# A change to a kernel

A Trainium2 kernel in Tile for eight cores. Each change is traced through the code before it is run; then its result is given, and at the end why.

## The inputs

From the reference program:

~~~python
kernel_name = 'mk_prb_d1_jaxref_r8_18aa20'
~~~

The reference program's inputs, by name, type and shape, before any split over the cores:

~~~text
L0_attn_x: bfloat16 [2, 1024, 256]
L0_attn_wq_down: bfloat16 [256, 192]
L0_attn_wq_nope: bfloat16 [192, 2048]
L0_attn_wq_rope: bfloat16 [192, 1024]
L0_attn_wkv_down: bfloat16 [256, 64]
L0_attn_wv_up: bfloat16 [64, 3072]
L0_attn_wk_nope: bfloat16 [64, 2048]
L0_attn_wk_rope: bfloat16 [64, 1024]
L0_attn_wo: bfloat16 [3072, 256]
L0_ffn_gate_w: bfloat16 [32, 256]
L0_ffn_w_gate_proj: bfloat16 [32, 96, 256]
L0_ffn_w_up_proj: bfloat16 [32, 96, 256]
L0_ffn_w_down_proj: bfloat16 [32, 256, 96]
~~~

## The kernel

This version passes the check below.

~~~python
import numpy as np
import ml_dtypes
import concourse.bass as bass
import concourse.tile as tile
from concourse import mybir
from concourse.kernels.custom_comms.mesh import tile_mesh_allgather_device, tile_mesh_alltoall_device
BF = mybir.dt.bfloat16
F32 = mybir.dt.float32
ACT = mybir.ActivationFunctionType
ALU = mybir.AluOpType
AX = mybir.AxisListType
ET = mybir.EngineType
G4 = ("core_b", "hbm")
CORES = [list(range(8))]
def input_shard_spec():
    return {
        "L0_attn_x": ("core_a", None, None),
        "L0_attn_wq_nope": (None, G4),
        "L0_attn_wq_rope": (None, G4),
        "L0_attn_wv_up": (None, G4),
        "L0_attn_wk_nope": (None, G4),
        "L0_attn_wk_rope": (None, G4),
        "L0_attn_wo": (G4, None),
        "L0_ffn_w_gate_proj": (G4, None, None),
        "L0_ffn_w_up_proj": (G4, None, None),
        "L0_ffn_w_down_proj": (G4, None, None),
    }
def _tables():
    inv = 1.0 / 10000.0 ** (np.arange(0, 64, 2, dtype=np.float32) / np.float32(64))
    fr = np.outer(np.arange(1024, dtype=np.float32), inv).astype(np.float32)
    c = np.cos(fr).T
    s = np.sin(fr).T
    cos = np.concatenate([c, c, c, c], 0)
    sin = np.concatenate([-s, s, -s, s], 0)
    return cos.astype(ml_dtypes.bfloat16), sin.astype(ml_dtypes.bfloat16)
def _consts():
    k = np.zeros((128, 288), np.float32)
    k[:, 0:128] = np.eye(128)
    k[:, 128:256] = 0.25 * np.eye(128)
    for r in range(8):
        for p in range(16):
            k[r * 16 + p, 256 + (r // 4) * 16 + p] = 1.0
    return k.astype(ml_dtypes.bfloat16)
def kernel(tc, ins, outs):
    nc = tc.nc
    out = outs[0]
    x = ins["L0_attn_x"]
    SCALE = 1.0 / 192.0**0.5
    RLO, RHI = 1e-30, 1e25
    cos_np, sin_np = _tables()
    cos_d = nc.inline_tensor(cos_np, name="ropecos")
    sin_d = nc.inline_tensor(sin_np, name="ropesin")
    k_d = nc.inline_tensor(_consts(), name="kconsts")
    with (
        tc.tile_pool(name="cst", bufs=1) as cp,
        tc.tile_pool(name="wrk", bufs=3) as wp,
        tc.tile_pool(name="pss", bufs=2, space=bass.MemoryType.PSUM) as psS,
        tc.tile_pool(name="psa", bufs=2, space=bass.MemoryType.PSUM) as psA,
        tc.tile_pool(name="psb", bufs=2, space=bass.MemoryType.PSUM) as psB,
        nc.allow_non_contiguous_dma(reason="weight layouts"),
    ):
        def big():
            return psS.tile([128, 1024], F32, name="s")
        def pa(dt=F32):
            return psA.tile([128, 512 if dt == F32 else 1024], dt, name="a")
        def pb(dt=F32):
            return psB.tile([128, 512 if dt == F32 else 1024], dt, name="b")
        xs = cp.tile([128, 8, 256], BF, name="xs")
        xv = x[0].rearrange("(j p) c -> p j c", p=128)
        nc.sync.dma_start(out=xs[:, 0:4, :], in_=xv[:, 0:4, :])
        nc.sync.dma_start(out=xs[:, 4:8, :], in_=xv[:, 4:8, :])
        kc = cp.tile([128, 288], BF, name="kc")
        nc.scalar.dma_start(out=kc[:], in_=k_d[:, :])
        ident = kc[:, 0:128]
        qident = kc[:, 128:256]
        sel = kc[:, 256:288]
        wqd = cp.tile([128, 2, 192], BF, name="wqd")
        nc.scalar.dma_start(out=wqd[:], in_=ins["L0_attn_wq_down"].rearrange("(h c) r -> c h r", c=128))
        wkn = cp.tile([64, 512], BF, name="wkn")
        nc.gpsimd.dma_start(out=wkn[:], in_=ins["L0_attn_wk_nope"][:, :])
        gw = cp.tile([32, 256], BF, name="gw")
        nc.gpsimd.dma_start(out=gw[:], in_=ins["L0_ffn_gate_w"][:, :])
        wqn = cp.tile([96, 2, 512], BF, name="wqn")
        nc.scalar.dma_start(out=wqn[:], in_=ins["L0_attn_wq_nope"].rearrange("(h r) n -> r h n", r=96))
        wg = cp.tile([128, 6, 256], BF, name="wg")
        wu = cp.tile([128, 6, 256], BF, name="wu")
        nc.sync.dma_start(out=wg[:], in_=ins["L0_ffn_w_gate_proj"].rearrange("e i c -> (e i) c").rearrange("(p k) c -> p k c", k=6))
        wqr = cp.tile([96, 2, 256], BF, name="wqr")
        nc.sync.dma_start(out=wqr[:], in_=ins["L0_attn_wq_rope"].rearrange("(h r) n -> r h n", r=96))
        wkvd = cp.tile([128, 2, 2, 64], BF, name="wkvd")
        nc.sync.dma_start(out=wkvd[:, :, 0, :], in_=ins["L0_attn_wkv_down"].rearrange("(h c) r -> c h r", c=128))
        wkr = cp.tile([64, 256], BF, name="wkr")
        nc.gpsimd.dma_start(out=wkr[:], in_=ins["L0_attn_wk_rope"][:, :])
        nc.sync.dma_start(out=wu[:], in_=ins["L0_ffn_w_up_proj"].rearrange("e i c -> (e i) c").rearrange("(p k) c -> p k c", k=6))
        cosT = cp.tile([128, 1024], BF, name="cosT")
        sinT = cp.tile([128, 1024], BF, name="sinT")
        nc.sync.dma_start(out=cosT[:], in_=cos_d[:, :])
        nc.sync.dma_start(out=sinT[:], in_=sin_d[:, :])
        wd = cp.tile([128, 2, 8, 96], BF, name="wd")
        for hh in range(2):
            nc.sync.dma_start(out=wd[:, hh, :, :], in_=ins["L0_ffn_w_down_proj"][:, hh * 128:(hh + 1) * 128, :].rearrange("e c i -> c e i"))
        wvu = cp.tile([64, 768], BF, name="wvu")
        nc.gpsimd.dma_start(out=wvu[:], in_=ins["L0_attn_wv_up"][:, :])
        wo = cp.tile([96, 8, 256], BF, name="wo")
        nc.sync.dma_start(out=wo[:], in_=ins["L0_attn_wo"].rearrange("(n d) c -> d n c", d=96))
        eps = cp.tile([128, 8], F32, name="eps")
        nc.gpsimd.memset(eps[:], 1e-5)
        mhalf = cp.tile([128, 8], F32, name="mhalf")
        nc.gpsimd.memset(mhalf[:], -0.5)
        va = cp.tile([128, 8, 65], BF, name="va")
        nc.gpsimd.memset(va[:, :, 64:65], 1.0)
        pid = nc.vector.partition_id()
        loc0 = nc.vector.snap((pid % 4) * 8)
        st = cp.tile([128, 8, 6], F32, name="st")
        mv = cp.tile([128, 8, 2], F32, name="mv")
        rstd = cp.tile([128, 8], F32, name="rstd")
        nbias = cp.tile([128, 8], F32, name="nbias")
        xn = cp.tile([128, 8, 256], BF, name="xn")
        xnT = cp.tile([128, 2, 1024], BF, name="xnT")
        wqdT = cp.tile([96, 2, 256], BF, name="wqdT")
        gwT = cp.tile([128, 2, 32], BF, name="gwT")
        wknT = cp.tile([128, 4, 64], BF, name="wknT")
        chT = cp.tile([128, 4, 256], BF, name="chT")
        bq = cp.tile([128, 2, 2, 2, 64], BF, name="bq")
        wqrP = cp.tile([128, 2, 256], BF, name="wqrP")
        wkrP = cp.tile([64, 4, 2, 32], BF, name="wkrP")
        wkrS = cp.tile([64, 2, 2, 32], BF, name="wkrS")
        wqrS = cp.tile([128, 2, 128], BF, name="wqrS")
        wgT = cp.tile([128, 6, 2, 2, 128], BF, name="wgT")
        wgTf = wgT[:].rearrange("p a b k e -> p (a b k) e")
        wdT = cp.tile([128, 6, 256], BF, name="wdT")
        wvT = cp.tile([96, 2, 4, 64], BF, name="wvT")
        wvo = cp.tile([128, 2, 256], BF, name="wvo")
        latT = cp.tile([128, 1024], BF, name="latT")
        KT = cp.tile([128, 4, 1024], BF, name="KT")
        QT = cp.tile([128, 4, 1024], BF, name="QT")
        hT = cp.tile([128, 6, 1024], BF, name="hT")
        wexp = cp.tile([128, 1024], BF, name="wexp")
        vcopy = lambda o, i: nc.vector.tensor_copy(out=o, in_=i)
        acopy = lambda o, i: nc.scalar.copy(o, i)
        with tc.manual_schedule(engines={ET.PE, ET.Activation, ET.Pool, ET.DVE}):
            def bn(j):
                nc.vector.bn_stats(out=st[:, j, :], in_=xs[:, j, :])
            def ag(j):
                nc.vector.bn_aggr(out=mv[:, j, :], in_=st[:, j, :])
            def rs_(hf):
                sl = slice(4 * hf, 4 * hf + 4)
                nc.gpsimd.tensor_tensor(out=rstd[:, sl], in0=mv[:, sl, 1], in1=eps[:, sl], op=ALU.add)
                nc.gpsimd.tensor_tensor(out=rstd[:, sl], in0=rstd[:, sl], in1=mhalf[:, sl], op=ALU.pow)
            def xtrans(hf, ev):
                pt = pa(BF)
                for ch in range(2):
                    for jj in range(4):
                        nc.tensor.transpose(pt[:, ch * 512 + jj * 128: ch * 512 + (jj + 1) * 128], xn[:, 4 * hf + jj, ch * 128:(ch + 1) * 128], ident)
                ev(xnT[:, :, hf * 512:(hf + 1) * 512], pt[:].rearrange("p (a b) -> p a b", a=2))
            blocks = [(w, ch, k) for k in range(6) for w in range(2) for ch in range(2)]
            def wtrans(n0, ev):
                pt = pb(BF)
                for n in range(8):
                    w, ch, k = blocks[n0 + n]
                    nc.tensor.transpose(pt[:, n * 128:(n + 1) * 128], (wg, wu)[w][:, k, ch * 128:(ch + 1) * 128], ident)
                ev(wgTf[:, n0:n0 + 8, :], pt[:].rearrange("p (a b) -> p a b", a=8))
            def wdtrans(k0, nk, ev):
                pt = pb(BF)
                for k in range(nk):
                    for hh in range(2):
                        nc.tensor.transpose(pt[:, k * 256 + hh * 128:k * 256 + (hh + 1) * 128], wd[:, hh, :, :].rearrange("p e (i k) -> p (e i) k", k=6)[:, :, k0 + k], ident)
                ev(wdT[:, k0:k0 + nk, :], pt[:, 0:nk * 256].rearrange("p (a b) -> p a b", a=nk))
            junk = cp.tile([128, 512], BF, name="junk")
            nc.vector.memset(junk[:], 0.0)
            pj = big()
            for i in range(9):
                nc.tensor.matmul(pj[:, 0:512], junk[:, 0:128], junk[:], start=True, stop=True)
            bn(0)
            bn(1)
            for j in range(2, 8):
                ag(j - 2)
                bn(j)
                if j == 5:
                    rs_(0)
            ag(6)
            ag(7)
            rs_(1)
            nc.gpsimd.tensor_copy(out=wkvd[:, :, 1, :], in_=wkvd[:, :, 0, :])
            for j in range(2):
                wv_ = wkr[:].rearrange("p (h f j) -> p h f j", h=4, j=2)[:, :, :, j]
                nc.gpsimd.tensor_copy(out=wkrP[:, :, j, :], in_=wv_)
                nc.gpsimd.tensor_copy(out=wkrS[:, :, 1 - j, :], in_=wv_[:, 0:2, :])
            ptw = pb(BF)
            for ch in range(2):
                for q in range(2):
                    nc.tensor.transpose(ptw[0:96, (q * 2 + ch) * 128:(q * 2 + ch + 1) * 128], wqd[:, ch, q * 96:(q + 1) * 96], ident)
            acopy(wqdT[:].rearrange("p a b -> p (a b)"), ptw[0:96, 0:512])
            ptn = pa(BF)
            for h in range(4):
                nc.tensor.transpose(ptn[:, h * 64: (h + 1) * 64], wkn[:, h * 128:(h + 1) * 128], ident[0:64, 0:64])
            for ch in range(2):
                nc.tensor.transpose(ptn[:, 256 + ch * 32: 256 + ch * 32 + 32], gw[:, ch * 128:(ch + 1) * 128], ident[0:32, 0:32])
            acopy(wknT[:].rearrange("p a b -> p (a b)"), ptn[:, 0:256])
            acopy(gwT[:].rearrange("p a b -> p (a b)"), ptn[:, 256:320])
            for hf in range(2):
                for j in range(4 * hf, 4 * hf + 4):
                    nc.vector.tensor_scalar(xn[:, j, :], xs[:, j, :], mv[:, j, 0:1], rstd[:, j:j + 1], ALU.subtract, ALU.mult)
            pc = big()
            for h in range(4):
                for q in range(2):
                    nc.tensor.matmul(pc[:, h * 256:(h + 1) * 256], wqn[:, q, h * 128:(h + 1) * 128], wqdT[:, q, :], start=q == 0, stop=q == 1)
            acopy(chT[:], pc[:].rearrange("p (a b) -> p a b", a=4))
            xtrans(0, acopy)
            xtrans(1, vcopy)
            pr = pb()
            for ch in range(2):
                for q in range(2):
                    nc.tensor.matmul(pr[:, ch * 256:(ch + 1) * 256], wqdT[:, q, ch * 128:(ch + 1) * 128], wqr[:, q, :], start=q == 0, stop=q == 1)
            for j in range(2):
                acopy(wqrP[:].rearrange("p a (h j f) -> p (a h) j f", h=4, j=2)[:, :, j, :],
                      pr[:].rearrange("p (ah f j) -> p ah f j", ah=8, j=2)[:, :, :, j])
                vcopy(wqrS[:].rearrange("p a (h j f) -> p a h j f", h=2, j=2)[:, :, :, 1 - j, :],
                      pr[:].rearrange("p (a h f j) -> p a h f j", a=2, h=4, j=2)[:, :, 0:2, :, j])
        with tc.manual_schedule(engines={ET.Pool}):
            pb_ = pa()
            for h in range(4):
                for ch in range(2):
                    o = ch * 256 + (h // 2) * 128 + (1 - h % 2) * 64
                    nc.tensor.matmul(pb_[:, o:o + 64], chT[:, h, ch * 128:(ch + 1) * 128], wknT[:, h, :], start=True, stop=True)
            def unit(u):
                J, k = 1 - u // 6, u % 6
                js = slice(J * 512, (J + 1) * 512)
                pg = pa()
                pu = pb()
                for ch in range(2):
                    nc.tensor.matmul(pg[:], wgT[:, k, 0, ch, :], xnT[:, ch, js], start=ch == 0, stop=ch == 1)
                for ch in range(2):
                    nc.tensor.matmul(pu[:], wgT[:, k, 1, ch, :], xnT[:, ch, js], start=ch == 0, stop=ch == 1)
                th = wp.tile([128, 512], F32, name="th", bufs=3)
                sg = wp.tile([128, 512], BF, name="sg", bufs=3)
                uw = wp.tile([128, 512], BF, name="uw", bufs=8)
                nc.scalar.activation(th[:], pg[:], ACT.Tanh, scale=0.5)
                nc.vector.scalar_tensor_tensor(out=sg[:], in0=th[:], scalar=1.0, in1=pg[:], op0=ALU.add, op1=ALU.mult)
                nc.vector.tensor_tensor(out=uw[:], in0=pu[:], in1=sg[:], op=ALU.mult)
                (nc.vector if u > 9 else nc.gpsimd).tensor_tensor(out=hT[:, k, js], in0=uw[:], in1=wexp[:, js], op=ALU.mult)
            pk = big()
            pl = pa()
            for J in range(2):
                for ch in range(2):
                    nc.tensor.matmul(pk[:, J * 512:(J + 1) * 512], wkvd[:, ch, :, :].rearrange("p a b -> p (a b)"), xnT[:, ch, J * 512:(J + 1) * 512], start=ch == 0, stop=ch == 1)
            for j in range(8):
                for ch in range(2):
                    nc.tensor.matmul(pl[:, j * 32:(j + 1) * 32], xnT[:, ch, j * 128:(j + 1) * 128], gwT[:, ch, :], start=ch == 0, stop=ch == 1)
            wtrans(0, acopy)
            lg = cp.tile([128, 8, 32], F32, name="lg")
            vcopy(lg[:].rearrange("p a b -> p (a b)"), pl[:, 0:256])
            acopy(latT[:], pk[:])
            acopy(bq[:].rearrange("p a b c d -> p (a b c d)"), pb_[:])
            ropes = {}
            def rope_start(which, pair, t2eng=None):
                pp = big()
                for J in range(2):
                    o = pp[:, J * 512:(J + 1) * 512]
                    if which == "k":
                        nc.tensor.matmul(o, wkrP[:, 2 * pair:2 * pair + 2, :, :].rearrange("p a b c -> p (a b c)"), latT[0:64, J * 512:(J + 1) * 512], start=True, stop=True)
                    else:
                        for ch in range(2):
                            nc.tensor.matmul(o, wqrP[:, ch, pair * 128:(pair + 1) * 128], xnT[:, ch, J * 512:(J + 1) * 512], start=ch == 0, stop=ch == 1)
                raw = wp.tile([128, 1024], BF, name="raw")
                acopy(raw[:], pp[:])
                sw = wp.tile([128, 1024], BF, name="sw")
                for a in range(4 if pair else 0):
                    b = a ^ 1
                    nc.sync.dma_start(out=sw[b * 32:(b + 1) * 32, :], in_=raw[a * 32:(a + 1) * 32, :])
                t2 = wp.tile([128, 1024], BF, name="t2")
                ropes[which, pair] = (raw, sw, t2)
            def rope_sw(which):
                pp = big()
                for J in range(2):
                    o = pp[:, J * 512:(J + 1) * 512]
                    if which == "k":
                        nc.tensor.matmul(o, wkrS[:].rearrange("p a b c -> p (a b c)"), latT[0:64, J * 512:(J + 1) * 512], start=True, stop=True)
                    else:
                        for ch in range(2):
                            nc.tensor.matmul(o, wqrS[:, ch, :], xnT[:, ch, J * 512:(J + 1) * 512], start=ch == 0, stop=ch == 1)
                raw, sw, t2 = ropes[which, 0]
                ropes[which, 0] = (raw, pp, t2)
            def rope_t2(which, pair, eng):
                raw, sw, t2 = ropes[which, pair]
                eng.tensor_tensor(out=t2[:], in0=sw[:], in1=sinT[:], op=ALU.mult)
            def rope_mul(which, pair):
                raw, sw, t2 = ropes[which, pair]
                t1 = wp.tile([128, 1024], BF, name="t1")
                nc.vector.tensor_tensor(out=t1[:], in0=raw[:], in1=cosT[:], op=ALU.mult)
                ropes[which, pair] = (t1, sw, t2)
            def rope_end(which, pair):
                dst = KT if which == "k" else QT
                t1, sw, t2 = ropes[which, pair]
                for q in range(2):
                    s = slice(q * 64, (q + 1) * 64)
                    nc.vector.tensor_tensor(out=dst[s, 2 * pair + q, :], in0=t1[s, :], in1=t2[s, :], op=ALU.add)
            def qabs(pair):
                pp = big()
                for J in range(2):
                    for ch in range(2):
                        nc.tensor.matmul(pp[:, J * 512:(J + 1) * 512], bq[:, ch, pair, :, :].rearrange("p a b -> p (a b)"), xnT[:, ch, J * 512:(J + 1) * 512], start=ch == 0, stop=ch == 1)
                acopy(QT[64:128, 2 * pair, :], pp[64:128, :])
                acopy(QT[0:64, 2 * pair + 1, :], pp[0:64, :])
            def latcopy(h, eng):
                lo = 64 if h % 2 == 0 else 0
                eng.tensor_copy(out=KT[lo:lo + 64, h, :], in_=latT[lo:lo + 64, :])
            top = cp.tile([128, 8, 8], F32, name="top")
            for j in range(8):
                nc.vector.max(out=top[:, j, :], in_=lg[:, j, :])
            lgl = cp.tile([128, 8, 8], F32, name="lgl")
            vcopy(lgl[:], lg[:, :, bass.ds(loc0, 8)])
            dt_ = cp.tile([128, 8, 16], F32, name="dt_")
            mx = top[:, :, 0:1].broadcast_to([128, 8, 8])
            nc.vector.tensor_tensor(out=dt_[:, :, 0:8], in0=top[:], in1=mx, op=ALU.subtract)
            nc.vector.tensor_tensor(out=dt_[:, :, 8:16], in0=lgl[:], in1=mx, op=ALU.subtract)
            ex = cp.tile([128, 8, 16], F32, name="ex")
            nc.scalar.activation(ex[:], dt_[:], ACT.Exp)
            rope_start("q", 0)
            rope_sw("q")
            msk = cp.tile([128, 8, 8], F32, name="msk")
            nc.vector.tensor_tensor(out=msk[:], in0=lgl[:], in1=top[:, :, 7:8].broadcast_to([128, 8, 8]), op=ALU.is_ge)
            latcopy(0, nc.vector)
            sm = cp.tile([128, 8], F32, name="sm")
            nc.vector.tensor_reduce(out=sm[:], in_=ex[:, :, 0:8], axis=AX.X, op=ALU.add)
            nc.vector.tensor_tensor(out=msk[:], in0=msk[:], in1=ex[:, :, 8:16], op=ALU.mult)
            nc.vector.reciprocal(out=sm[:], in_=sm[:])
            latcopy(1, nc.gpsimd)
            latcopy(2, nc.gpsimd)
            latcopy(3, nc.gpsimd)
            nc.vector.scalar_tensor_tensor(out=msk[:], in0=msk[:], scalar=0.5, in1=sm[:].unsqueeze(2).broadcast_to([128, 8, 8]), op0=ALU.mult, op1=ALU.mult)
            wrep = cp.tile([128, 64, 16], BF, name="wrep")
            vcopy(wrep[:], msk[:].rearrange("p a b -> p (a b)").unsqueeze(2).broadcast_to([128, 64, 16]))
            wtrans(8, acopy)
            rope_t2("q", 0, nc.vector)
            rope_mul("q", 0)
            rope_start("k", 0)
            pt = pa(BF)
            for j in range(8):
                nc.tensor.transpose(pt[:, j * 128:(j + 1) * 128], wrep[:, j * 8:(j + 1) * 8, :].rearrange("p a b -> p (a b)"), ident)
            acopy(wexp[:], pt[:])
            rope_sw("k")
            rope_t2("k", 0, nc.vector)
            wtrans(16, acopy)
            rope_mul("k", 0)
            qabs(0)
            rope_end("k", 0)
            pv = pa()
            for i in range(8):
                for ch in range(2):
                    nc.tensor.matmul(pv[:, i * 64:(i + 1) * 64], xnT[:, ch, i * 128:(i + 1) * 128], wkvd[:, ch, 0, :], start=ch == 0, stop=ch == 1)
            acopy(va[:, :, 0:64], pv[:].rearrange("p (a b) -> p a b", a=8))
            groups = {
                "B": [[(0, 0), (1, 256), (2, 512), (3, 768)]],
                "J": [[(0, 0), (1, 512)], [(2, 0), (3, 512)], [(4, 0), (5, 512), (7, 896)], [(6, 0)]],
            }
            T0 = {"A": 0, "B": 256, "J": 512}
            TN = {"A": 2, "B": 2, "J": 4}
            loc = {}
            pcs = {}
            ctxn = {}
            cT = {}
            po = {}
            part = {}
            rsall = cp.tile([128, 32], F32, name="rsall")
            rscol = {"J": 0, "B": 16, "A": 24}
            def mask(P, off):
                nc.gpsimd.affine_select(out=P[:, off:off + 128], in_=P[:, off:off + 128], pattern=[[1, 128]], compare_op=ALU.is_ge, fill=0.0, base=0, channel_multiplier=-1)
            def smm(ps, blk, h, i, off):
                t0 = max(T0[blk], 128 * i)
                w = T0[blk] + 128 * TN[blk] - t0
                nc.tensor.matmul(ps[:, off:off + w], KT[:, h, i * 128:(i + 1) * 128], QT[:, h, t0:t0 + w], start=True, stop=True)
                return t0, off + w
            def scores(blk, h, g):
                ps = big()
                P = wp.tile([128, 1024], BF, name="P", bufs=12)
                tot = 0
                for i, off in groups[blk][g]:
                    t0, e = smm(ps, blk, h, i, off)
                    loc[blk, h, i] = (P, off, t0)
                    tot = max(tot, e)
                nc.scalar.activation(P[:, 0:tot], ps[:, 0:tot], ACT.Exp, scale=SCALE)
                for i, off in groups[blk][g]:
                    if 128 * i >= T0[blk]:
                        mask(P, off)
            def scoresA(pair):
                ps = big()
                P = wp.tile([128, 1024], BF, name="P", bufs=12)
                for q in range(2):
                    for i, off in ((0, q * 512), (1, q * 512 + 256)):
                        t0, e = smm(ps, "A", 2 * pair + q, i, off)
                        loc["A", 2 * pair + q, i] = (P, off, t0)
                nc.scalar.activation(P[:].rearrange("p (q s) -> p q s", q=2)[:, :, 0:384], ps[:].rearrange("p (q s) -> p q s", q=2)[:, :, 0:384], ACT.Exp, scale=SCALE)
                for q in range(2):
                    mask(P, q * 512)
                    mask(P, q * 512 + 256)
            def pvmm(blk, h, jjs):
                if (blk, h) not in pcs:
                    pcs[blk, h] = pa()
                pc = pcs[blk, h]
                for jj in jjs:
                    j = T0[blk] // 128 + jj
                    for i in range(j + 1):
                        P, off, t0 = loc[blk, h, i]
                        o = off + 128 * j - t0
                        nc.tensor.matmul(pc[:, jj * 65:jj * 65 + 65], P[:, o:o + 128], va[:, i, :], start=i == 0, stop=i == j)
            def norm(blk, h):
                n = TN[blk]
                if blk not in ctxn:
                    ctxn[blk] = cp.tile([128, n, 256], BF, name="ctxn" + blk)
                    cT[blk] = cp.tile([128, 2, n * 128], BF, name="cT" + blk)
                pcv = pcs[blk, h][:, 0:n * 65].rearrange("p (a b) -> p a b", a=n)
                c0 = rscol[blk] + h * n
                rs = rsall[:, c0:c0 + n]
                nc.vector.reciprocal(out=rs, in_=pcv[:, :, 64])
                nc.vector.tensor_tensor(out=ctxn[blk][:, :, h * 64:(h + 1) * 64], in0=pcv[:, :, 0:64], in1=rs.unsqueeze(2).broadcast_to([128, n, 64]), op=ALU.mult)
            def ctxT(blk, pair):
                n = TN[blk]
                pt = pa(BF)
                for jj in range(n):
                    nc.tensor.transpose(pt[:, jj * 128:(jj + 1) * 128], ctxn[blk][:, jj, pair * 128:(pair + 1) * 128], ident)
                vcopy(cT[blk][:, pair, :], pt[:, 0:n * 128])
            def tailA():
                pc = big()
                pcv = pc[:].rearrange("p (h j b) -> p h j b", h=4, j=2)
                rs = rsall[:, 24:32].rearrange("p (h j) -> p h j", h=4)
                ctxn["A"] = cp.tile([128, 2, 256], BF, name="ctxnA")
                cT["A"] = cp.tile([128, 2, 256], BF, name="cTA")
                cv = ctxn["A"][:].rearrange("p j (h c) -> p h j c", h=4)
                for hp in range(2):
                    for h in (2 * hp, 2 * hp + 1):
                        for j in range(2):
                            for i in range(j + 1):
                                P, off, t0 = loc["A", h, i]
                                o = off + 128 * j - t0
                                nc.tensor.matmul(pcv[:, h, j, 0:65], P[:, o:o + 128], va[:, i, :], start=i == 0, stop=i == j)
                    sl = slice(2 * hp, 2 * hp + 2)
                    nc.vector.reciprocal(out=rs[:, sl, :], in_=pcv[:, sl, :, 64])
                    nc.vector.tensor_tensor(out=cv[:, sl, :, :], in0=pcv[:, sl, :, 0:64], in1=rs[:, sl, :].unsqueeze(3).broadcast_to([128, 2, 2, 64]), op=ALU.mult)
                okr = cp.tile([128, 32], F32, name="okr")
                okn = cp.tile([128, 1], F32, name="okn")
                part["A"] = cp.tile([128, 516], BF, name="partA")
                nc.vector.tensor_scalar(okr[:], rsall[:], RLO, None, ALU.is_ge)
                nc.vector.scalar_tensor_tensor(out=okr[:], in0=rsall[:], scalar=RHI, in1=okr[:], op0=ALU.is_le, op1=ALU.mult)
                nc.vector.tensor_reduce(out=okn[:], in_=okr[:], axis=AX.X, op=ALU.add)
                nc.vector.tensor_scalar(part["A"][:, 512:516], okn[:].broadcast_to([128, 4]), -1.0, 32.0, ALU.mult, ALU.add)
                pt = pa(BF)
                for hp in range(2):
                    for jj in range(2):
                        nc.tensor.transpose(pt[:, hp * 256 + jj * 128:hp * 256 + (jj + 1) * 128], ctxn["A"][:, jj, hp * 128:(hp + 1) * 128], ident)
                    vcopy(cT["A"][:, hp, :], pt[:, hp * 256:(hp + 1) * 256])
            def down(blk, jp):
                po[blk, jp] = pb()
                t0 = T0[blk] // 128 + 2 * jp
                nc.tensor.matmul(po[blk, jp][:], qident, xs[:, t0:t0 + 2, :].rearrange("p a b -> p (a b)"), start=True, stop=False)
                for q in range(2):
                    for k in range(6):
                        nc.tensor.matmul(po[blk, jp][:, q * 256:(q + 1) * 256], hT[:, k, (t0 + q) * 128:(t0 + q + 1) * 128], wdT[:, k, :], start=False, stop=False)
            def proj(blk, pair):
                for jj in range(TN[blk]):
                    nc.tensor.matmul(po[blk, jj // 2][:, (jj % 2) * 256:(jj % 2 + 1) * 256], cT[blk][:, pair, jj * 128:(jj + 1) * 128], wvo[:, pair, :], start=False, stop=pair == 1 and jj % 2 == 1)
            def evac(blk):
                n = TN[blk]
                if blk not in part:
                    part[blk] = cp.tile([128, n * 256], BF, name="part" + blk)
                if n == 4:
                    acopy(part[blk][:, 0:512], po[blk, 0][:])
                    vcopy(part[blk][:, 512:1024], po[blk, 1][:])
                else:
                    acopy(part[blk][:, 0:256], po[blk, 0][:, 0:256])
                    vcopy(part[blk][:, 256:512], po[blk, 0][:, 256:512])
            got = {}
            red = {}
            every = {}
            XW = {"J": 1024, "B": 512, "A": 516}
            def send(blk):
                if blk not in got:
                    got[blk] = cp.tile([128, XW[blk]], BF, name="got" + blk)
                tile_mesh_alltoall_device(tc, got[blk][:], part[blk][:], "R (S p) f -> S (R p) f", replica_groups=CORES, stream=blk)
            def reduce(blk):
                n = TN[blk]
                xw = XW[blk]
                if blk not in red:
                    red[blk] = cp.tile([32, xw], BF, name="red" + blk)
                    every[blk] = cp.tile([128, 2, xw], BF, name="every" + blk)
                hw = n * 128
                for q in range(2):
                    e = xw if q else hw
                    ps = pa()
                    nc.tensor.matmul(ps[0:32, 0:e - q * hw], sel, got[blk][:, q * hw:e], start=True, stop=True)
                    (vcopy if q else acopy)(red[blk][:, q * hw:e], ps[0:32, 0:e - q * hw])
                tile_mesh_allgather_device(tc, every[blk][:], red[blk][:], "R (b p) f -> S (R p) b f", {"b": 2}, replica_groups=CORES, stream=blk)
                for b in range(2):
                    (nc.scalar if b and blk == "A" else nc.sync).dma_start(out=out[b, T0[blk]:T0[blk] + 128 * n, :].rearrange("(j p) c -> p j c", p=128), in_=every[blk][:, b, 0:n * 256].rearrange("p (j c) -> p j c", j=n))
            def exact_attention():
                Qf = QT[:].rearrange("p h t -> p (h t)")
                Kf = KT[:].rearrange("p h t -> p (h t)")
                with tc.For_i(0, 4, 1) as h:
                    for j in range(8):
                        blk = "A" if j < 2 else "B" if j < 4 else "J"
                        jj = j - T0[blk] // 128
                        w = 128 * (j + 1)
                        ps = big()
                        for s0 in range(0, w, 512):
                            e = min(w, s0 + 512)
                            nc.tensor.matmul(ps[:, s0:e], Qf[:, bass.ds(h * 1024 + j * 128, 128)], Kf[:, bass.ds(h * 1024 + s0, e - s0)], start=True, stop=True)
                        sc = wp.tile([128, 1024], F32, name="sc", bufs=2)
                        vcopy(sc[:, 0:w], ps[:, 0:w])
                        nc.gpsimd.affine_select(out=sc[:, j * 128:w], in_=sc[:, j * 128:w], pattern=[[-1, 128]], compare_op=ALU.is_ge, fill=-3.4e38, base=0, channel_multiplier=1)
                        mx_ = wp.tile([128, 1], F32, name="mx_")
                        nc.vector.tensor_reduce(out=mx_[:], in_=sc[:, 0:w], axis=AX.X, op=ALU.max)
                        nc.vector.tensor_scalar(sc[:, 0:w], sc[:, 0:w], mx_[:], None, ALU.subtract)
                        P = wp.tile([128, 1024], BF, name="P", bufs=12)
                        nc.scalar.activation(P[:, 0:w], sc[:, 0:w], ACT.Exp, scale=SCALE)
                        pt = pa(BF)
                        for i in range(j + 1):
                            nc.tensor.transpose(pt[:, i * 128:(i + 1) * 128], P[:, i * 128:(i + 1) * 128], ident)
                        PT = wp.tile([128, 1024], BF, name="P", bufs=12)
                        vcopy(PT[:, 0:w], pt[:, 0:w])
                        pc = pa()
                        for i in range(j + 1):
                            nc.tensor.matmul(pc[:, 0:65], PT[:, i * 128:(i + 1) * 128], va[:, i, :], start=i == 0, stop=i == j)
                        ri = wp.tile([128, 1], F32, name="ri")
                        nc.vector.reciprocal(out=ri[:], in_=pc[:, 64:65])
                        nc.vector.tensor_scalar(ctxn[blk][:, jj, bass.ds(h * 64, 64)], pc[:, 0:64], ri[:], None, ALU.mult)
                for blk in ("J", "B", "A"):
                    ctxT(blk, 0)
                    ctxT(blk, 1)
                    for jp in range(TN[blk] // 2):
                        down(blk, jp)
                    proj(blk, 0)
                    proj(blk, 1)
                    evac(blk)
                    send(blk)
                    reduce(blk)
            def wvprep1():
                pt = pb(BF)
                for h in range(4):
                    for q in range(2):
                        nc.tensor.transpose(pt[0:96, (q * 4 + h) * 64:(q * 4 + h + 1) * 64], wvu[:, h * 192 + q * 96:h * 192 + (q + 1) * 96], ident[0:64, 0:64])
                vcopy(wvT[:].rearrange("p q h l -> p (q h l)"), pt[0:96, 0:512])
            def wvprep2():
                pw = pa()
                for h in range(4):
                    for q in range(2):
                        nc.tensor.matmul(pw[(h % 2) * 64:(h % 2) * 64 + 64, (h // 2) * 256:(h // 2 + 1) * 256], wvT[:, q, h, :], wo[:, 2 * h + q, :], start=q == 0, stop=q == 1)
                acopy(wvo[:].rearrange("p a b -> p (a b)"), pw[:])
            rope_end("q", 0)
            wvprep1()
            wdtrans(0, 4, acopy)
            fill = {
                (0, 1): [lambda: rope_start("q", 1), lambda: rope_t2("q", 1, nc.gpsimd)],
                (0, 2): [lambda: rope_mul("q", 1)],
                (0, 3): [lambda: rope_start("k", 1), lambda: rope_t2("k", 1, nc.gpsimd)],
                (1, 0): [lambda: rope_mul("k", 1), lambda: wdtrans(4, 2, acopy)],
                (1, 1): [lambda: qabs(1)],
                (1, 2): [lambda: rope_end("q", 1)],
                (1, 3): [lambda: rope_end("k", 1)],
                (2, 1): [wvprep2],
            }
            fu = {(0, 0): 0, (0, 1): 1, (0, 2): 2, (0, 3): 3, (1, 0): 4, (1, 2): 5, (1, 3): 6, (2, 0): 7, (2, 2): 8, (2, 3): 9, (3, 0): 10, (3, 2): 11}
            for h in range(4):
                for g in range(4):
                    scores("J", h, g)
                    if h > 0 and g == 1:
                        pvmm("J", h - 1, [0, 1])
                    if h > 0 and g == 2:
                        pvmm("J", h - 1, [2, 3])
                        norm("J", h - 1)
                    for f in fill.get((h, g), []):
                        f()
                    if (h, g) in fu:
                        unit(fu[h, g])
                if h == 2:
                    ctxT("J", 0)
            scores("B", 0, 0)
            pvmm("J", 3, [0, 1])
            scores("B", 1, 0)
            pvmm("J", 3, [2, 3])
            norm("J", 3)
            down("J", 0)
            scores("B", 2, 0)
            down("J", 1)
            ctxT("J", 1)
            proj("J", 0)
            scores("B", 3, 0)
            proj("J", 1)
            evac("J")
            send("J")
            for h in range(4):
                if h % 2 == 0:
                    scoresA(h // 2)
                pvmm("B", h, [0, 1])
                norm("B", h)
            ctxT("B", 0)
            ctxT("B", 1)
            reduce("J")
            tailA()
            down("B", 0)
            proj("B", 0)
            proj("B", 1)
            evac("B")
            send("B")
            down("A", 0)
            proj("A", 0)
            proj("A", 1)
            evac("A")
            send("A")
            reduce("B")
            reduce("A")
        ones = cp.tile([128, 1], BF, name="ones")
        nc.gpsimd.memset(ones[:], 1.0)
        pf = pb()
        nc.tensor.matmul(pf[0:1, 0:2], ones[:], every["A"][:, :, 512], start=True, stop=True)
        bad = cp.tile([1, 1], mybir.dt.int32, name="bad")
        badf = cp.tile([1, 1], F32, name="badf")
        nc.vector.tensor_reduce(out=badf[:], in_=pf[0:1, 0:2], axis=AX.X, op=ALU.add)
        vcopy(bad[:], badf[:])
        nbad = nc.values_load(bad[:], skip_runtime_bounds_check_because="only compared with zero, never used as an address")
        with tc.If(nbad > 0):
            exact_attention()
~~~

## The check

Each version is built for the chip and then run in the instruction-level simulator with its race detector on. The run must end, and the outputs must be finite and agree with the reference within bounds. A version can fail by a data race, a semaphore race, a deadlock, NaN or inf, wrong values, a read of memory that it has not written, or a refusal by the build. The simulator fills memory that was never written with NaN and refuses most reads of bytes that still belong to an earlier tile. Tile gives a tile its slot at its first write; tiles of one tag take their slots in the order in which the code first writes them, while other ready work may be reordered; a deadlock over slots is found when the kernel is built.

## Change 1, to the kernel above

~~~diff
--- before.py
+++ after.py
@@ -217,7 +217,7 @@
                       pr[:].rearrange("p (ah f j) -> p ah f j", ah=8, j=2)[:, :, :, j])
                 vcopy(wqrS[:].rearrange("p a (h j f) -> p a h j f", h=2, j=2)[:, :, :, 1 - j, :],
                       pr[:].rearrange("p (a h f j) -> p a h f j", a=2, h=4, j=2)[:, :, 0:2, :, j])
-        with tc.manual_schedule(engines={ET.Pool}):
+        with tc.manual_schedule(engines={ET.SP}):
             pb_ = pa()
             for h in range(4):
                 for ch in range(2):
@@ -437,13 +437,6 @@
                     sl = slice(2 * hp, 2 * hp + 2)
                     nc.vector.reciprocal(out=rs[:, sl, :], in_=pcv[:, sl, :, 64])
                     nc.vector.tensor_tensor(out=cv[:, sl, :, :], in0=pcv[:, sl, :, 0:64], in1=rs[:, sl, :].unsqueeze(3).broadcast_to([128, 2, 2, 64]), op=ALU.mult)
-                okr = cp.tile([128, 32], F32, name="okr")
-                okn = cp.tile([128, 1], F32, name="okn")
-                part["A"] = cp.tile([128, 516], BF, name="partA")
-                nc.vector.tensor_scalar(okr[:], rsall[:], RLO, None, ALU.is_ge)
-                nc.vector.scalar_tensor_tensor(out=okr[:], in0=rsall[:], scalar=RHI, in1=okr[:], op0=ALU.is_le, op1=ALU.mult)
-                nc.vector.tensor_reduce(out=okn[:], in_=okr[:], axis=AX.X, op=ALU.add)
-                nc.vector.tensor_scalar(part["A"][:, 512:516], okn[:].broadcast_to([128, 4]), -1.0, 32.0, ALU.mult, ALU.add)
                 pt = pa(BF)
                 for hp in range(2):
                     for jj in range(2):
@@ -456,9 +449,19 @@
                 for q in range(2):
                     for k in range(6):
                         nc.tensor.matmul(po[blk, jp][:, q * 256:(q + 1) * 256], hT[:, k, (t0 + q) * 128:(t0 + q + 1) * 128], wdT[:, k, :], start=False, stop=False)
-            def proj(blk, pair):
-                for jj in range(TN[blk]):
-                    nc.tensor.matmul(po[blk, jj // 2][:, (jj % 2) * 256:(jj % 2 + 1) * 256], cT[blk][:, pair, jj * 128:(jj + 1) * 128], wvo[:, pair, :], start=False, stop=pair == 1 and jj % 2 == 1)
+            def proj(blk, jp):
+                for pair in range(2):
+                    for q in range(2):
+                        jj = 2 * jp + q
+                        nc.tensor.matmul(po[blk, jp][:, q * 256:(q + 1) * 256], cT[blk][:, pair, jj * 128:(jj + 1) * 128], wvo[:, pair, :], start=False, stop=pair == 1 and q == 1)
+            def check_sums():
+                okr = cp.tile([128, 32], F32, name="okr")
+                okn = cp.tile([128, 1], F32, name="okn")
+                part["A"] = cp.tile([128, 516], BF, name="partA")
+                nc.vector.tensor_scalar(okr[:], rsall[:], RLO, None, ALU.is_ge)
+                nc.vector.scalar_tensor_tensor(out=okr[:], in0=rsall[:], scalar=RHI, in1=okr[:], op0=ALU.is_le, op1=ALU.mult)
+                nc.vector.tensor_reduce(out=okn[:], in_=okr[:], axis=AX.X, op=ALU.add)
+                nc.vector.tensor_scalar(part["A"][:, 512:516], okn[:].broadcast_to([128, 4]), -1.0, 32.0, ALU.mult, ALU.add)
             def evac(blk):
                 n = TN[blk]
                 if blk not in part:
@@ -528,8 +531,7 @@
                     ctxT(blk, 1)
                     for jp in range(TN[blk] // 2):
                         down(blk, jp)
-                    proj(blk, 0)
-                    proj(blk, 1)
+                        proj(blk, jp)
                     evac(blk)
                     send(blk)
                     reduce(blk)
@@ -573,37 +575,36 @@
                         unit(fu[h, g])
                 if h == 2:
                     ctxT("J", 0)
-            scores("B", 0, 0)
+            scoresA(0)
             pvmm("J", 3, [0, 1])
-            scores("B", 1, 0)
+            scoresA(1)
             pvmm("J", 3, [2, 3])
             norm("J", 3)
+            scores("B", 0, 0)
+            scores("B", 1, 0)
+            tailA()
+            scores("B", 2, 0)
+            ctxT("J", 1)
+            scores("B", 3, 0)
+            for h in range(4):
+                pvmm("B", h, [0, 1])
+                norm("B", h)
             down("J", 0)
-            scores("B", 2, 0)
+            proj("J", 0)
             down("J", 1)
-            ctxT("J", 1)
-            proj("J", 0)
-            scores("B", 3, 0)
             proj("J", 1)
             evac("J")
             send("J")
-            for h in range(4):
-                if h % 2 == 0:
-                    scoresA(h // 2)
-                pvmm("B", h, [0, 1])
-                norm("B", h)
             ctxT("B", 0)
             ctxT("B", 1)
-            reduce("J")
-            tailA()
             down("B", 0)
             proj("B", 0)
-            proj("B", 1)
             evac("B")
             send("B")
+            reduce("J")
             down("A", 0)
             proj("A", 0)
-            proj("A", 1)
+            check_sums()
             evac("A")
             send("A")
             reduce("B")
~~~

### Trace

1. The diff, hunk by hunk.
   - The second `manual_schedule` names `ET.SP` instead of `ET.Pool`, so Pool becomes free for reordering and SP's queue becomes fixed.
   - The `okr`/`okn`/`part["A"]` block leaves `tailA`. It touches `rsall` and `part["A"][:, 512:516]`.
   - `proj(blk, pair)` becomes `proj(blk, jp)`, with the pair loop inside. It touches `po` banks and `stop`.
   - `check_sums` receives the removed block unchanged.
   - `exact_attention` calls `proj(blk, jp)` directly after each `down`.
   - The tail is reordered: A's scores and `tailA` go ahead of B's, J's `down` goes after B's norms, `reduce("J")` goes after `send("B")`, and `check_sums` precedes `evac("A")`. It touches tags `s`, `a`, `b`, `P` and the collective streams.

2. Schedule hunk. Does any Pool instruction rely on the fixed order? In this block the visible Pool instructions are `latcopy(1..3)`, two `rope_t2` calls, the `hT` multiplies for u 0..9, and `mask`. Each acts on tile operands: `affine_select` reads and writes `P[:, off:off + 128]` after the Exp that wrote it, and `pvmm` reads it later. Tile derives these dependencies and their semaphores from the accesses, so freeing Pool loses no wait. The GPSIMD page of the Trainium skill warns that consecutive Pool instructions are no barrier between Q7 cores; `mask` follows an ACT write at the same partitions, and the `hT` multiply is elementwise, so neither reads another core's preceding output.

3. SP in fixed order. The visible SP instructions are four `sw` DMAs for q pair 1, four for k pair 1, then the output DMAs of J, B, and A's b=0. Each `sw` DMA waits on `raw`, produced by PE and ACT. Could an early SP entry wait on a later one? The J output waits on `every["J"]`, whose gather precedes it in code; `send("A")` and the B gather come later and feed nothing of J. No backward edge appears. Which queue the mesh helpers use is not printed; the program order on each core is identical: send J, send B, gather J, send A, gather B, gather A.

4. `proj`. For J, jp=0 gives jj 0 and 1, with columns 0:256 and 256:512 of `po["J",0]`; jp=1 gives jj 2 and 3 in `po["J",1]`. For B and A only jp=0 is called, and TN=2 gives jj 0 and 1. Pairs 0 and 1 both run, so nothing is omitted by dropping the second call for B and A. Does the accumulation survive? `down` opens with `qident` over all 512 columns with `start=True`, and all later matmuls have `start=False`; by the Trainium skill's PSUM page that first flag clears the bank's bits and later matmuls add. The only `stop` is pair 1, q 1, which is the final matmul in the bank.

5. Operands of `proj("J", 0)`. It now needs both pairs of `cT["J"]`. Pair 0 is written by `ctxT("J", 0)` at the end of h=2, after `norm("J", 1)` at h=2, g=2. Pair 1 is written by `ctxT("J", 1)`, after `norm("J", 3)` and before `down("J", 0)`. `wvo` comes from `wvprep2` at (2,1). For B, both `ctxT` calls precede `proj`; for A, `tailA` writes both.

6. `rsall`. Are all 32 columns written before `check_sums` reads them? J uses 0..15 (h*4, four each), B uses 16..23, A uses 24..31. The J and B norms and `tailA` all precede the call. With the old placement, `tailA` in its new position would have read B's columns unwritten; moving the block closes exactly that. `part["A"]` is made there before `evac("A")`, whose `if blk not in part` then skips, so the 516-wide tile is kept. Columns 0:256, 256:512 and 512:516 are all written before `send("A")`.

7. Tag `P`, 12 slots. J writes tiles 1..16. Then `scoresA(0)` is 17, `scoresA(1)` 18, and B's heads 19..22. Tile 17 needs tile 5, which is J head 1's first; its readers are in `pvmm("J", 1, ...)` at h=2. Tile 22 needs tile 10, J head 2, read during h=3. J head 3's tiles 13..16 need no displacement. All releases precede the need.

8. Tag `s`, two slots of two banks. Order: A0, A1, B0, B1, `tailA`'s `pc`, B2, B3. A0 and A1 are freed by their Exp. Does `pc` wait on something behind it? It needs B0's slot, freed by B0's Exp; its matmuls read P tiles 17 and 18 and `va`, all earlier. B3 needs `pc` or B2 freed, by the DVE normalisation inside `tailA` or by B2's Exp. In `scoresA`, i=0 fills 256 columns and i=1 fills 128, so the Exp's 384 columns per half are written.

9. `tailA`'s banks. Heads 0,1 sit in the first bank, 2,3 in the second. Groups (h, j) open one at a time, so each `start` comes after the previous group ended. DVE reads hp 0 while PE may write hp 1 in the other bank.

10. Tags `a` and `b`. In `a`, the order is J3 context, `tailA`'s `pt`, `ctxT("J",1)`, B contexts 0..3, `ctxT("B")` twice, then the `reduce` pieces. J3 closes with `norm("J", 3)`, and each B context closes before the next but one. In `b`, `po["J",0]` and `po["J",1]` occupy both slots until `evac("J")`; `down("B", 0)` follows it, and `down("A", 0)` can take J1's freed slot. No tile needs a release from code behind it.

11. Collectives. `reduce("J")` now overlaps the B exchange. Could they share state? `send` and `reduce` pass `stream=blk`, so J and B have separate streams, and `got`, `red`, `every` have separate names. The J gather depends on `got["J"]` by data through `sel` and `red`. The helpers' internal semaphores are not printed; nothing visible crosses streams.

12. Fallback. In `exact_attention`, both `ctxT` calls precede the jp loop, and `down` then `proj` fill the same `po` bank before `evac`. `part["A"]` keeps its 516 columns. Shapes are unchanged and no new SBUF tile is added.

13. Weighing. The riskiest new access is the read of all of `rsall` after A has been moved before B; the position of `check_sums()` after the B norms closes it. The freed Pool order is covered by tracked tile dependencies. What remains uncertain is how the mesh helpers behave with Pool reorderable and SP fixed. The forecast is a pass.

Verdict before the run: it passes the check (chance of passing: 77 in 100).

### Result

The version passed the check.

## Why change 1 passed

A near version read memory that it had not written, or went out of bounds:

~~~text
concourse.bass_interp.WorkerFailure: Worker process crashed during simulation: 1 (exit code 1), 2 (exit code 1), 3 (exit code 1), 4 (exit code 1), 5 (exit code 1), 6 (exit code 1), 7 (exit code 1), 8 (exit code 1)
Worker 1 raised RuntimeError: Attempt to read data for sbuf tensor rsall_440 (id: 63) accessed memory that's partially uninitialized
(The other workers' errors are in this exception's `raised`, and on stderr.)
~~~

From that version to this one:

~~~diff
--- before.py
+++ after.py
@@ -438,11 +438,4 @@
                     nc.vector.reciprocal(out=rs[:, sl, :], in_=pcv[:, sl, :, 64])
                     nc.vector.tensor_tensor(out=cv[:, sl, :, :], in0=pcv[:, sl, :, 0:64], in1=rs[:, sl, :].unsqueeze(3).broadcast_to([128, 2, 2, 64]), op=ALU.mult)
-                okr = cp.tile([128, 32], F32, name="okr")
-                okn = cp.tile([128, 1], F32, name="okn")
-                part["A"] = cp.tile([128, 516], BF, name="partA")
-                nc.vector.tensor_scalar(okr[:], rsall[:], RLO, None, ALU.is_ge)
-                nc.vector.scalar_tensor_tensor(out=okr[:], in0=rsall[:], scalar=RHI, in1=okr[:], op0=ALU.is_le, op1=ALU.mult)
-                nc.vector.tensor_reduce(out=okn[:], in_=okr[:], axis=AX.X, op=ALU.add)
-                nc.vector.tensor_scalar(part["A"][:, 512:516], okn[:].broadcast_to([128, 4]), -1.0, 32.0, ALU.mult, ALU.add)
                 pt = pa(BF)
                 for hp in range(2):
@@ -462,4 +455,12 @@
                         jj = 2 * jp + q
                         nc.tensor.matmul(po[blk, jp][:, q * 256:(q + 1) * 256], cT[blk][:, pair, jj * 128:(jj + 1) * 128], wvo[:, pair, :], start=False, stop=pair == 1 and q == 1)
+            def check_sums():
+                okr = cp.tile([128, 32], F32, name="okr")
+                okn = cp.tile([128, 1], F32, name="okn")
+                part["A"] = cp.tile([128, 516], BF, name="partA")
+                nc.vector.tensor_scalar(okr[:], rsall[:], RLO, None, ALU.is_ge)
+                nc.vector.scalar_tensor_tensor(out=okr[:], in0=rsall[:], scalar=RHI, in1=okr[:], op0=ALU.is_le, op1=ALU.mult)
+                nc.vector.tensor_reduce(out=okn[:], in_=okr[:], axis=AX.X, op=ALU.add)
+                nc.vector.tensor_scalar(part["A"][:, 512:516], okn[:].broadcast_to([128, 4]), -1.0, 32.0, ALU.mult, ALU.add)
             def evac(blk):
                 n = TN[blk]
@@ -604,4 +605,5 @@
             down("A", 0)
             proj("A", 0)
+            check_sums()
             evac("A")
             send("A")
~~~

The change moves `tailA()` ahead of B's `pvmm`/`norm` loop, and the easiest thing to break there is the read of all of `rsall`. Its 32 columns are filled by `norm` and `tailA`: J writes 0..15, B 16..23, A 24..31, as `rscol` and `c0 = rscol[blk] + h * n` give. In the kernel before the change the block with `okr` stood in `tailA`, and was safe there only because the B loop ran earlier.

In the new order the B columns are still unwritten when `tailA` runs. The version holds because the block became `check_sums()`, called after `proj("A", 0)`, behind all four `norm("B", h)` calls.

The near version kept the block in `tailA`, and its run stopped on `rsall_440` "partially uninitialized". That fits 24 of 32 columns written; the first whole read is `nc.vector.tensor_scalar(okr[:], rsall[:], RLO, None, ALU.is_ge)`, the likely reader, since the message names only the tensor. The rule comes from the check and the message: an SBUF read such as this one, of bytes that no earlier instruction wrote, is refused. Tile orders accesses from the program's order, so it cannot make an earlier read wait for a write issued later.

`check_sums` also precedes `evac("A")`, so `part["A"]` keeps its 516 columns.

On a chip. No chip run of this version is shown, and a pass in the simulator leaves that open.

The trace in hindsight. Step 6 decided it: it counted columns 0..15, 16..23 and 24..31, and said the old placement "would have read B's columns unwritten", which the near version's run bears out. Recounted, the P tiles (J 1..16, A 17 and 18, B 19..22), the order of tag `s` and the `proj` columns agree with the code. Step 3's order of gathers (J, B, A) and of sends (J, B, A) matches the calls. Steps 3 and 11 left the mesh helpers' queues and semaphores open because they are not printed; the result settles that the simulator found no race or deadlock there. Whether the `exact_attention` branch of step 12 was entered is not shown.

To carry over. When a block that writes part of a shared tile is moved ahead of another writer, list which columns are written before each whole-tile read, and check that any whole-tile read standing inside the moved block still follows every writer.
